# A change to a kernel

A Trainium2 kernel in raw Bass. Each change is traced through the code before it is run; then its result is given, and at the end why.

## The inputs

From the reference program:

~~~python
kernel_name = 'mk_adaln_d1_jaxref_r4_f7cf9a'
~~~

The reference program's inputs, by name, type and shape:

~~~text
L0_attn_x: float32 [4, 1024, 512]
L0_attn_ln1_g: float32 [512]
L0_attn_ln1_b: float32 [512]
L0_attn_ln2_g: float32 [512]
L0_attn_ln2_b: float32 [512]
L0_attn_tm_w: float32 [512]
L0_attn_tm_u: float32 [512]
L0_attn_tm_mu_r: float32 [512]
L0_attn_tm_mu_k: float32 [512]
L0_attn_tm_mu_v: float32 [512]
L0_attn_tm_Wr: float32 [512, 512]
L0_attn_tm_Wk: float32 [512, 512]
L0_attn_tm_Wv: float32 [512, 512]
L0_attn_tm_Wout: float32 [512, 512]
L0_attn_cm_mu_r: float32 [512]
L0_attn_cm_mu_k: float32 [512]
L0_attn_cm_Wr: float32 [512, 512]
L0_attn_cm_Wk: float32 [512, 512]
L0_attn_cm_Wv: float32 [512, 512]
L0_ffn_Wr: float32 [8, 512]
L0_ffn_Wg: float32 [8, 352, 512]
L0_ffn_Wu: float32 [8, 352, 512]
L0_ffn_Wd: float32 [8, 512, 352]
L0_ffn_Wsg: float32 [704, 512]
L0_ffn_Wsu: float32 [704, 512]
L0_ffn_Wsd: float32 [512, 704]
L0_c: float32 [4, 512]
L0_wmod: float32 [512, 3072]
~~~

## The kernel

This version passes the check below. Parts that the changes do not touch are left out, as marked.

~~~python
from contextlib import ExitStack
import concourse.bass as bass
from concourse import mybir
ALU = mybir.AluOpType
ACT = mybir.ActivationFunctionType
AX = mybir.AxisListType
F32 = mybir.dt.float32
F32R = mybir.dt.float32r
I32 = mybir.dt.int32
P = 128
D = 512
C = D // P
B, T = 4, 1024
N = B * T
# ... lines 15 to 20 stand in the diff
        self.sem = sem
# ... lines 22 to 27 stand in the diff
        self.p = offset % 2
        self.n = offset if pair is None else 2 * pair + offset
# ... lines 30 to 37 stand in the diff
    for t in range(-lead, low):
        body(Tile(None, t, count))
    with eng.Fori(0, (high - low) // 2) as k:
        for j in range(2):
            body(Tile(k, low + j, count))
    for t in range(high, count + lag):
        body(Tile(None, t, count))
def build(nc, io, out):
    x_d = io["x"].rearrange("b t d -> (b t) d")
    out_d = out.rearrange("b t d -> (b t) d")
    def scratch(name, shape, dt=F32):
        return nc.dram_tensor(name, shape, dt).ap()
    mod_d = scratch("mod_rows", [B, 6 * D])
    h_d = scratch("h_rows", [N, D])
    o_d = scratch("timemix_rows", [N, D])
# ... lines 53 to 58 stand in the diff
            return at.enter_context(nc.sbuf_tensor(name, shape, dt))
        def sem(name):
            return ctx.enter_context(nc.semaphore(name))
        def pair_of_sems(name):
            return [sem(f"{name}{p}") for p in range(2)]
        def steps(name, *names):
            return Steps(sem(name), *names)
        def flat(ap):
            return ap.rearrange("p a b -> p (a b)")
        psum = [ctx.enter_context(nc.psum_tensor(f"bank{i}", [P, D], F32)) for i in range(8)]
        ident = sb("ident", [P, P])
# ... lines 70 to 74 left out
        G1, B1, G2, B2, MUR, MUK, MUV, MUR2, MUK2 = range(9)
        logits = sb("logits", [P, NT, 8])
        wrt = sb("wrt", [P, C, 8])
# ... lines 78 to 91 stand in the diff
            mod1 = sb("mod1", [P, B, 2, D], at=a1)
            x_t = sb("x_t", [P, 2, D], at=a1)
            st1 = sb("st1", [P, 2, 6], at=a1)
# ... lines 95 to 121 left out
        with ExitStack() as a2:
# ... lines 123 to 143 left out
            x2r_t = sb("x2r_t", [P, 2, D], at=a2)
            xr_t = sb("xr_t", [P, 2, D], at=a2)
# ... lines 146 to 151 stand in the diff
        w_in = pair_of_sems("w_in")
        mod_out = sem("mod_out")
        mod1_in = sem("mod1_in")
        mod2_in = sem("mod2_in")
        x_in = pair_of_sems("x_in")
        h_out = pair_of_sems("h_out")
        o_out = pair_of_sems("o_out")
        h_in = pair_of_sems("h_in")
        o_in = pair_of_sems("o_in")
        x2_out = pair_of_sems("x2_out")
        x2_in = pair_of_sems("x2_in")
# ... lines 163 to 168 stand in the diff
        mod_mm = sem("mod_mm")
        mod_vec = sem("mod_vec")
# ... lines 171 to 173 left out
        ln_vec = steps("ln_vec", "x_stats", "x_moments", "xhat", "scaled", "h", "h_stats", "h_moments", "hhat")
# ... lines 175 to 194 left out
        post2_act = steps("post2_act", "sr2", "relu", "k2")
        tk_pe = steps("tk_pe", "turned", "cv")
        tk_act = steps("tk_act", "k2_hi")
        tk_vec = steps("tk_vec", "k2_lo")
        fin_vec = steps("fin_vec", "y", "gated", "stats", "moments", "xhat", "scaled", "h3")
        fin_pool = steps("fin_pool", "x3", "xres", "var", "rstd")
# ... lines 201 to 206 stand in the diff
            chunks = len(act_hi)
            for i in range(chunks):
                pe.matmul(acc, act_hi[i], w_hi[i], start=(i == 0), stop=False)
                pe.matmul(acc, act_hi[i], w_lo[i], start=False, stop=False)
                last = pe.matmul(acc, act_lo[i], w_hi[i], start=False, stop=(i == chunks - 1))
            return last
        def chunks_of(ap, n=C):
            return [ap[:, c, :] for c in range(n)]
        def turn(pe, bank, rows):
            for c in range(C):
                last = pe.transpose(bank[:, c * P:(c + 1) * P], rows[:, c * P:(c + 1) * P], ident[:])
            return last
        def bank_chunks(bank):
            return bank[:].rearrange("p (c t) -> p c t", c=C)
        PS_R, PS_K, PS_V, PS_O, PS_T1, PS_TR = psum[0:6]
        PS_R2, PS_K2, PS_CV, PS_T2, PS_TK, PS_T3, PS_LG = psum[0:7]
        def wait_a1(eng):
            for p in range(2):
                eng.wait_ge(h_out[p], 16 * (NT // 2))
# ... lines 226 to 241 stand in the diff
            names = ["ln1_g", "ln1_b", "ln2_g", "ln2_b", "mu_r", "mu_k", "mu_v", "mu_r2", "mu_k2"]
            sp.dma_start(cT[:], io["cT"].rearrange("(c p) b -> p c b", p=P)).then_inc(wmod_in, 16)
            for c in range(C):
                sp.dma_start(wmod[:, c, :], io["wmod"].rearrange("(c p) n -> p c n", p=P)[:, c, :]).then_inc(wmod_in, 16)
            for i, name in enumerate(names):
                sp.dma_start(vecs[:, i, :], io[name].rearrange("(c p) -> p c", p=P),
                             allow_slow_non_contiguous=True).then_inc(vec_in, 16)
            sp.dma_start(wrt[:], io["wrT"].rearrange("(c p) e -> p c e", p=P)).then_inc(vec_in, 16)
# ... lines 250 to 262 left out
            def load_x(t):
                row = sp.snap(t.n * P) if t.pair is not None else t.n * P
# ... lines 265 to 267 left out
            def store_h(t):
                row = sp.snap(t.n * P) if t.pair is not None else t.n * P
# ... lines 270 to 284 left out
            def load_ho(t):
                row = sp.snap(t.n * P) if t.pair is not None else t.n * P
# ... lines 287 to 291 left out
            def store_x2(t):
                row = sp.snap(t.n * P) if t.pair is not None else t.n * P
                sp.wait_ge(*x2_pool.done(t.n, "x2"))
                sp.dma_start(x2_d[bass.ds(row, P), :], x2_t[:, t.p, :]).then_inc(x2_out[t.p], 16)
            def load_fin(t):
                row = sp.snap(t.n * P) if t.pair is not None else t.n * P
# ... lines 298 to 303 left out
            def store_xres(t):
                row = sp.snap(t.n * P) if t.pair is not None else t.n * P
                sp.wait_ge(*fin_pool.done(t.n, "xres"))
                sp.dma_start(xres_d[bass.ds(row, P), :], xr_t[:, t.p, :]).then_inc(xres_out[t.p], 16)
            def store_h3(t):
                row = sp.snap(t.n * P) if t.pair is not None else t.n * P
                sp.wait_ge(*fin_vec.done(t.n, "h3"))
                sp.dma_start(h3_d[bass.ds(row, P), :], h3_t[:, t.p, :]).then_inc(h3_out[t.p], 16)
            def a2_step(t):
                for stage_of, shift in ((store_x2, -3), (store_xres, 2), (store_h3, 2), (load_ho, -5), (load_fin, 0)):
                    s = t.back(shift)
# ... lines 315 to 326 stand in the diff
            pool.wait_ge(const_pool, 2)
            pool.affine_select(out=ident[:], in_=ident[:], compare_op=ALU.not_equal, fill=1.0, base=0,
                               pattern=[[-1, P]], channel_multiplier=1).then_inc(const_ready, 1)
            pool.tensor_scalar(keep[:], keep_i[:], 0.0, None, ALU.is_gt).then_inc(const_ready, 1)
            pool.wait_ge(const_ready, CONSTS)
            def x_rstd(t):
                pool.wait_ge(*ln_vec.done(t.n, "x_moments"))
                pool.tensor_tensor(var1[:, 0:1], mv1[:, t.p, 1:2], eps[:], ALU.add).then_inc(ln_pool.sem, 1)
# ... lines 335 to 381 left out
            def rstd_3(t):
                pool.wait_ge(*fin_vec.done(t.n, "moments"))
                pool.tensor_tensor(var2[:, 1:2], mv3[:, t.p, 1:2], eps[:], ALU.add).then_inc(fin_pool.sem, 1)
                pool.wait_ge(*fin_pool.done(t.n, "var"))
                pool.tensor_tensor(rstd3[:, t.p, :], var2[:, 1:2], minus_half[:], ALU.pow).then_inc(fin_pool.sem, 1)
            def a2_step(t):
                for stage_of, shift in ((x3, 2), (rstd_2, -2), (xres, 2), (diff_2, -1), (x2, -3), (rstd_3, 2)):
                    s = t.back(shift)
# ... lines 390 to 397 stand in the diff
                act.wait_ge(w_in[i % 2], 16 * (i // 2) + 16)
                if w == W2[0]:
                    act.wait_ge(mod_mm, 6)
                act.activation(flat(hi[w][:]), stage[i % 2][:], ACT.Copy).then_inc(wsplit_hi, 1)
            act.wait_ge(vec_in, 160)
            act.activation(wrt_hi[:], wrt[:], ACT.Copy).then_inc(wsplit_hi, 1)
            def h1T_of(t):
                act.wait_ge(*t1_pe.done(t.n, "turned"))
                if t.back(1).real():
                    act.wait_ge(*mix_vec.done(t.back(1).n, "first_col"))
                for c in range(C):
                    last = act.activation(h1T[:, t.p, c, 1:P + 1], PS_T1[:, c * P:(c + 1) * P], ACT.Identity,
# ... lines 410 to 473 left out
            def h3hi(t):
                if t.back(1).real():
                    act.wait_ge(*t3_pe.done(t.back(1).n, "logits"))
                act.wait_ge(*t3_pe.done(t.n, "turned"))
                act.activation(flat(h3_hi[:]), PS_T3[:], ACT.Copy).then_inc(t3_act.sem, 1)
            def a2_step(t):
                for stage_of, shift in ((k2hi, 1), (sr2_of, 0), (h2T_of, -1), (mix2_hi, -1), (k2_of, 0), (h3hi, 3)):
                    s = t.back(shift)
# ... lines 482 to 487 stand in the diff
            MOD_ORDER = [SA, CA, SB, CB, GA, GB]
            step = 0
            for i, m in enumerate(MOD_ORDER):
                dve.wait_ge(mod_mm, 6)
                if m in (GA, GB):
                    dve.wait_ge(mod_vec, step)
                    dve.tensor_scalar(gate_sign, psum[m][0:B, :], 0.0, 2.0, ALU.is_ge, ALU.mult).then_inc(mod_vec, 1)
                    dve.tensor_scalar(gate_neg, psum[m][0:B, :], -1.0, 0.25, ALU.mult, ALU.max).then_inc(mod_vec, 1)
# ... lines 496 to 663 left out
            def h3_of(t):
                batch = t.n // TPB
# ... lines 666 to 683 left out
            def logits_out(t):
                dve.wait_ge(*t3_pe.done(t.n, "logits"))
                dve.tensor_scalar(logits[:, bass.ds(t.n, 1), :].rearrange("p a e -> p (a e)"), PS_LG[:, 0:8], 1.0, None,
                                  ALU.mult).then_inc(t3_vec.sem, 1)
            def a2_step(t):
                for stage_of, shift in ((y_of, 2), (stats_2, -2), (k2lo, 1), (gated, 2), (moments_2, -2),
                                        (first_col_2, -1), (mixes_2, -1), (stats_3, 2), (mix_lo_2, -1), (moments_3, 2),
                                        (xhat_2, -2), (h3_of, 2), (h3lo, 3), (logits_out, 3)):
                    s = t.back(shift)
# ... lines 693 to 698 stand in the diff
            for m in range(6):
                for c in range(C):
                    last = pe.matmul(psum[m][0:B, :], cT[:, c, :], wmod[:, c, m * D:(m + 1) * D], start=(c == 0),
                                     stop=(c == C - 1))
                last.then_inc(mod_mm, 1)
# ... lines 704 to 777 left out
            def router(t):
                if t.back(1).real():
                    pe.wait_ge(*t3_vec.done(t.back(1).n, "copied"))
                pe.wait_ge(*t3_vec.done(t.n, "h3_lo"))
                product(pe, PS_LG[:, 0:8], chunks_of(h3_hi), chunks_of(h3_lo), chunks_of(wrt_hi),
                        chunks_of(wrt_lo)).then_inc(t3_pe.sem, 1)
            def a2_step(t):
                for stage_of, shift in ((r2, 0), (tk, 1), (t2, -1), (t3, 3), (k2, 0), (cv, 1), (router, 3)):
                    s = t.back(shift)
# ... lines 787 to 792 stand in the diff
    from concourse.bass_utils import run_bass_kernel_spmd as run
    def a(name):
        return np.asarray(inputs["L0_" + name])
    arrays = {"x": a("attn_x"), "cT": a("c").T, "wmod": a("wmod"), "u": a("attn_tm_u"), "wrT": a("ffn_Wr").T}
    for mine, name in (("ln1_g", "ln1_g"), ("ln1_b", "ln1_b"), ("ln2_g", "ln2_g"), ("ln2_b", "ln2_b"),
                       ("mu_r", "tm_mu_r"), ("mu_k", "tm_mu_k"), ("mu_v", "tm_mu_v"), ("mu_r2", "cm_mu_r"),
                       ("mu_k2", "cm_mu_k")):
        arrays[mine] = a("attn_" + name)
# ... lines 801 to 806 stand in the diff
          for name, v in arrays.items()}
    out = nc.dram_tensor("out", (B, T, D), F32, kind="ExternalOutput").ap()
    build(nc, io, out)
    r = run(nc, [{"in_" + name: v for name, v in arrays.items()}], core_ids=[0])
    return r.results[0]["out"]
~~~

## The check

Each version is built for the chip and then run in the instruction-level simulator with its race detector on. The run must end, and the outputs must be finite and agree with the reference within bounds. A version can fail by a data race, a semaphore race, a deadlock, NaN or inf, wrong values, a read of memory that it has not written, or a refusal by the build. The simulator fills memory that was never written with NaN and refuses most reads of bytes that still belong to an earlier tile. The race detector takes semaphore waits and drains, with what follows from them, as order. Queue order serves between TensorE's matmuls and transposes, except in the row-tile case below; on another engine it does not order a compute instruction's write after an earlier compute instruction's read, whatever the distance. It also counts as data races, when nothing orders them, two engines on one PSUM bank and 32-partition quadrant, reads included; two matmuls from different row tiles of one tiling mode into one bank and quadrant; and two Pool instructions in which different Q7 cores both read or both write the same 16 partitions, the cores being counted from each operand's start partition. A wait on an engine's compute instruction covers its earlier compute instructions. Most reads of SBUF or PSUM bytes last written under another tensor's name are refused, padding included.

## Change 1, to the kernel above

~~~diff
--- before.py
+++ after.py
@@ -15,6 +15,13 @@
 NT = N // P
 TPB = T // P
 EPS = 1e-5
+E = 8
+F = 352
+FK = -(-F // P)
+GU = 2 * F
+RAW = C * GU + FK * D
+R = 2 * P
+NJ = (2 * N + E * (R - 1)) // R
 LN_1E8 = 18.420680743952367
 class Steps:
     def __init__(self, sem, *names):
@@ -22,6 +29,11 @@
         self.at = {name: i + 1 for i, name in enumerate(names)}
     def done(self, n, name):
         return self.sem, n * len(self.at) + self.at[name]
+class Apart:
+    def __init__(self, sem, prefix, *names):
+        self.sem_of = {name: sem(f"{prefix}_{name}") for name in names}
+    def done(self, n, name):
+        return self.sem_of[name], n + 1
 class Tile:
     def __init__(self, pair, offset, count):
         self.pair, self.offset, self.count = pair, offset, count
@@ -30,8 +42,15 @@
         self.half = offset // 2 if pair is None else pair + offset // 2
     def back(self, d):
         return Tile(self.pair, self.offset - d, self.count)
+    def unit(self, half):
+        return Unit(2 * self.n + half, half)
     def real(self):
         return self.pair is not None or 0 <= self.offset < self.count
+class Unit:
+    def __init__(self, n, half):
+        self.n, self.half = n, half
+    def back(self, d):
+        return Unit(self.n - d, (self.half - d) % 2)
 def sweep(eng, count, lead, lag, body):
     low = lag + 2 + lag % 2
     high = count - lead - (count - lead) % 2
@@ -53,6 +72,9 @@
     x2_d = scratch("x2_rows", [N, D])
     xres_d = scratch("xres_rows", [N, D])
     h3_d = scratch("h3_rows", [N, D])
+    base_d = scratch("base_rows", [N, D])
+    xs_d = scratch("expert_in_rows", [NJ * R, D])
+    ys_d = scratch("expert_out_rows", [NJ * R, D])
     ctx = ExitStack()
     with ctx:
         def sb(name, shape, dt=F32, at=ctx):
@@ -78,14 +100,16 @@
         wrt_hi = sb("wrt_hi", [P, C, 8], F32R)
         wrt_lo = sb("wrt_lo", [P, C, 8], F32R)
         bridge_col = sb("bridge_col", [P, 1])
+        zero_rows = sb("zero_rows", [P, D])
         W1 = ["r", "k", "v", "o"]
         W2 = ["r2", "k2", "v2"]
         hi, lo = {}, {}
+        mixing = ctx.enter_context(ExitStack())
         for w in W1:
-            hi[w], lo[w] = sb(f"w_{w}_hi", [P, C, D], F32R), sb(f"w_{w}_lo", [P, C, D], F32R)
+            hi[w], lo[w] = sb(f"w_{w}_hi", [P, C, D], F32R, mixing), sb(f"w_{w}_lo", [P, C, D], F32R, mixing)
         with ExitStack() as first:
             wmod = sb("wmod", [P, C, 6 * D], at=first)
-        region2 = ctx.enter_context(ExitStack())
+        region2 = mixing.enter_context(ExitStack())
         for w in W2:
             hi[w], lo[w] = sb(f"w_{w}_hi", [P, C, D], F32R, region2), sb(f"w_{w}_lo", [P, C, D], F32R, region2)
         with ExitStack() as a1:
@@ -146,6 +170,56 @@
             h3_t = sb("h3_t", [P, 2, D], at=a2)
             h3_hi = sb("h3_hi", [P, C, P], F32R, a2)
             h3_lo = sb("h3_lo", [P, C, P], F32R, a2)
+        mixing.close()
+        gu_hi, gu_lo, dn_hi, dn_lo = [], [], [], []
+        def expert_weights(i, at):
+            gu_hi.append(sb(f"gu{i}_hi", [P, C, GU], F32R, at))
+            gu_lo.append(sb(f"gu{i}_lo", [P, C, GU], F32R, at))
+            dn_hi.append(sb(f"dn{i}_hi", [P, FK, D], F32R, at))
+            dn_lo.append(sb(f"dn{i}_lo", [P, FK, D], F32R, at))
+        raw = [sb(f"raw{i}", [P, RAW]) for i in range(2)]
+        ex_x = sb("ex_x", [P, 2, D])
+        ex_x_hi = sb("ex_x_hi", [P, 2, C, P], F32R)
+        ex_x_lo = sb("ex_x_lo", [P, 2, C, P], F32R)
+        sg_t = sb("sg_t", [P, F])
+        hid = sb("hid", [P, 2, FK * P])
+        hid_hi = sb("hid_hi", [P, FK, P], F32R)
+        hid_lo = sb("hid_lo", [P, FK, P], F32R)
+        y_rows = sb("y_rows", [P, 2, D])
+        sc_t = [y_rows[:, i, :] for i in range(2)]
+        w1 = sb("w1", [P, NT, 1])
+        w2 = sb("w2", [P, NT, 1])
+        slots = sb("slots", [P, 2, NT], I32)
+        eid = sb("eid", [P, NJ], I32)
+        expert_weights(2, ctx)
+        with ExitStack() as before_experts:
+            at = before_experts
+            mod3 = sb("mod3", [P, B, D], at=at)
+            base_t = sb("base_t", [P, 2, D], at=at)
+            xres_t = sb("xres_t", [P, 2, D], at=at)
+            route = {name: sb("route_" + name, [P, NT, E], at=at) for name in
+                     ("ex", "sc", "oh1", "oh2", "tmp", "both", "cur", "nxt", "pos")}
+            row = {name: sb("route_" + name, [P, NT, 1], at=at) for name in ("mx", "sum", "rec", "pick", "s1", "s2")}
+            iota_e = sb("iota_e", [P, NT, E], at=at)
+            iota_ei = sb("iota_ei", [P, NT, E], I32, at)
+            count = {name: sb("route_" + name, [P, 1, E], at=at) for name in ("total", "padded", "end", "end2", "start")}
+            count_i = sb("count_i", [P, E], I32, at)
+            first_row = sb("first_row", [P, NJ, E], at=at)
+            first_row_i = sb("first_row_i", [P, NJ, E], I32, at)
+            below = sb("below", [P, NJ, E], at=at)
+            eid_f = sb("eid_f", [P, NJ, 1], at=at)
+            earlier = sb("earlier", [P, P], at=at)
+            ones = sb("ones", [P, P], at=at)
+        expert_weights(3, ctx)
+        with ExitStack() as at:
+            cb_gb = sb("cb_gb", [P, B, D], at=at)
+            cb_base = sb("cb_base", [P, 2, D], at=at)
+            cb_y1 = sb("cb_y1", [P, 2, D], at=at)
+            cb_y2 = sb("cb_y2", [P, 2, D], at=at)
+            cb_out = sb("cb_out", [P, 2, D], at=at)
+        for i in range(2):
+            expert_weights(i, ctx)
+        gu_hi, gu_lo, dn_hi, dn_lo = (w[2:] + w[:2] for w in (gu_hi, gu_lo, dn_hi, dn_lo))
         vec_in = sem("vec_in")
         wmod_in = sem("wmod_in")
         u_in = sem("u_in")
@@ -163,6 +237,21 @@
         xr_in = pair_of_sems("xr_in")
         xres_out = pair_of_sems("xres_out")
         h3_out = pair_of_sems("h3_out")
+        zero_out = sem("zero_out")
+        raw_in = pair_of_sems("raw_in")
+        mod3_in = sem("mod3_in")
+        sx_in = pair_of_sems("sx_in")
+        sr_in = pair_of_sems("sr_in")
+        base_out = pair_of_sems("base_out")
+        sc_in = pair_of_sems("sc_in")
+        sc_out = pair_of_sems("sc_out")
+        ex_in = pair_of_sems("ex_in")
+        ys_out = pair_of_sems("ys_out")
+        gb_in = sem("gb_in")
+        cb_in = pair_of_sems("cb_in")
+        y1_in = pair_of_sems("y1_in")
+        y2_in = pair_of_sems("y2_in")
+        final_out = pair_of_sems("final_out")
         const_pool = sem("const_pool")
         const_ready = sem("const_ready")
         silu_c = sem("silu_c")
@@ -201,6 +290,32 @@
         t3_pe = steps("t3_pe", "turned", "logits")
         t3_act = steps("t3_act", "h3_hi")
         t3_vec = steps("t3_vec", "h3_lo", "copied")
+        zeroed = sem("zeroed")
+        ex_const_i = sem("ex_const_i")
+        ex_const = sem("ex_const")
+        pad_ready = sem("pad_ready")
+        route_vec = sem("route_vec")
+        route_exp = sem("route_exp")
+        route_pe = sem("route_pe")
+        route_done = sem("route_done")
+        sh_split_hi = sem("sh_split_hi")
+        sh_split_lo = sem("sh_split_lo")
+        shx_pe = steps("shx_pe", "turned")
+        shx_act = steps("shx_act", "hi")
+        shx_vec = steps("shx_vec", "lo")
+        shu_pe = Apart(sem, "shu_pe", "up", "turned", "down")
+        shu_act = steps("shu_act", "silu", "hid_hi")
+        shu_vec = Apart(sem, "shu_vec", "hid", "hid_lo")
+        base_vec = steps("base_vec", "gated", "base")
+        rx_pe = steps("rx_pe", "turned")
+        rx_act = steps("rx_act", "hi")
+        rx_vec = steps("rx_vec", "lo")
+        ru_pe = Apart(sem, "ru_pe", "up", "turned", "down")
+        ru_act = steps("ru_act", "silu", "hid_hi")
+        ru_vec = Apart(sem, "ru_vec", "hid", "hid_lo", "y")
+        rw_hi_act = steps("rw_hi_act", "gu_hi", "dn_hi")
+        rw_lo_vec = steps("rw_lo_vec", "gu_lo", "dn_lo")
+        cb_vec = steps("cb_vec", "first", "both", "gated", "out")
         ORDER = W1 + W2
         NW = len(ORDER)
         def product(pe, acc, act_hi, act_lo, w_hi, w_lo):
@@ -226,16 +341,37 @@
                 eng.wait_ge(o_out[p], 16 * (NT // 2))
         MOD_DONE = 14
         CONSTS = 5
+        ROUTE_BOTH = 17
         def bridge(dve, reached):
             dve.wait_ge(*reached)
             dve.tensor_copy(bridge_col[:], eps[:])
-        def finish_sync(sp):
-            sp.wait_ge(*fin_vec.done(NT - 1, "h3"))
+        def flat_of(weights, t):
+            return flat(weights[2 + t.p][:])
+        def scatter(pool, n):
+            pool.wait_ge(sc_in[n % 2], 16 * (n // 2) + 16)
+            for k in range(2):
+                pool.indirect_dma_start(xs_d, bass.IndirectOffsetOnAxis(ap=slots[:, k, n:n + 1], axis=0),
+                                        sc_t[n % 2], None).then_inc(sc_out[n % 2], 16)
+        def load_raw(sp, i, gu_rows, dn_rows):
+            whole = FK - 1
+            sp.dma_start(raw[i][:, 0:C * GU], gu_rows).then_inc(raw_in[i], 16)
+            sp.dma_start(raw[i][:, C * GU:C * GU + whole * D].rearrange("p (k d) -> p k d", k=whole),
+                         dn_rows[0:whole * P, :].rearrange("(k p) d -> p k d", p=P)).then_inc(raw_in[i], 16)
+            sp.dma_start(raw[i][0:F - whole * P, C * GU + whole * D:RAW], dn_rows[whole * P:F, :]).then_inc(raw_in[i], 16)
+        def wait_a2(eng):
+            eng.wait_ge(*t3_vec.done(NT - 1, "copied"))
             for p in range(2):
-                sp.wait_ge(xres_out[p], 16 * (NT // 2))
-                sp.wait_ge(h3_out[p], 16 * (NT // 2))
-            sp.dma_start(out_d, xres_d).then_inc(vec_in, 16)
-            sp.wait_ge(vec_in, 176)
+                eng.wait_ge(xres_out[p], 16 * (NT // 2))
+                eng.wait_ge(h3_out[p], 16 * (NT // 2))
+        def wait_shared(eng):
+            for p in range(2):
+                eng.wait_ge(base_out[p], 16 * (NT // 2))
+        def wait_routed(eng):
+            for p in range(2):
+                eng.wait_ge(ys_out[p], 16 * NJ)
+        PS_X, PS_G, PS_U, PS_H, PS_RT, PS_Y = psum[0], psum[1:3], psum[3:5], psum[5], psum[6], psum[7]
+        PS_PRE = PS_RT[:, 0:NT * E].rearrange("p (t e) -> p t e", e=E)
+        PS_TOT = PS_RT[:, NT * E:2 * NT * E].rearrange("p (t e) -> p t e", e=E)
         block = ctx.enter_context(nc.Block())
         @block.sync
         def _(sp):
@@ -315,12 +451,84 @@
                     if s.real():
                         stage_of(s)
             sweep(sp, NT, 5, 2, a2_step)
-            finish_sync(sp)
+            wait_a2(sp)
+            for i in range(2):
+                sp.wait_ge(pad_ready, 2)
+                load_raw(sp, i, io["sh_gu"][i], io["sh_dn"][i])
+            for b in range(B):
+                sp.dma_start(mod3[:, b, :], mod_d[b, 5 * D:6 * D].partition_broadcast(P)).then_inc(mod3_in, 16)
+            def load_shared(t):
+                row_of = sp.snap(t.n * P) if t.pair is not None else t.n * P
+                if t.back(2).real():
+                    sp.wait_ge(*shx_pe.done(t.back(2).n, "turned"))
+                sp.dma_start(ex_x[:, t.p, :], h3_d[bass.ds(row_of, P), :]).then_inc(sx_in[t.p], 16)
+                if t.back(2).real():
+                    sp.wait_ge(*base_vec.done(t.back(2).n, "base"))
+                sp.dma_start(xres_t[:, t.p, :], xres_d[bass.ds(row_of, P), :]).then_inc(sr_in[t.p], 16)
+            def store_base(t):
+                row_of = sp.snap(t.n * P) if t.pair is not None else t.n * P
+                sp.wait_ge(*base_vec.done(t.n, "base"))
+                sp.dma_start(base_d[bass.ds(row_of, P), :], base_t[:, t.p, :]).then_inc(base_out[t.p], 16)
+            def shared_step(t):
+                for stage_of, shift in ((store_base, 2), (load_shared, -2)):
+                    st = t.back(shift)
+                    if st.real():
+                        stage_of(st)
+            sweep(sp, NT, 2, 2, shared_step)
+            sp.wait_ge(route_done, 1)
+            def load_expert(t):
+                e = sp.value_load(eid[0:1, bass.ds(t.n, 1)], min_val=0, max_val=E - 1)
+                if t.back(2).real():
+                    sp.wait_ge(*rw_lo_vec.done(t.back(2).n, "dn_lo"))
+                else:
+                    sp.wait_ge(sh_split_lo, 4)
+                load_raw(sp, t.p, io["ex_gu"][bass.ds(e, 1)].rearrange("a p c -> (a p) c"),
+                         io["ex_dn"][bass.ds(e, 1)].rearrange("a f d -> (a f) d"))
+            def load_rows(t):
+                for half in range(2):
+                    u = t.unit(half)
+                    row_of = sp.snap(u.n * P) if t.pair is not None else u.n * P
+                    if t.back(1).real():
+                        sp.wait_ge(*rx_pe.done(u.back(2).n, "turned"))
+                    sp.dma_start(ex_x[:, half, :], xs_d[bass.ds(row_of, P), :]).then_inc(ex_in[half], 16)
+            for t in (Tile(None, j, NJ) for j in range(2)):
+                load_expert(t)
+            for p in range(2):
+                sp.wait_ge(sc_out[p], 32 * (NT // 2))
+            wait_shared(sp)
+            def routed_step(t):
+                if t.back(-1).real():
+                    load_rows(t.back(-1))
+                if t.real() and t.back(-2).real():
+                    load_expert(t.back(-2))
+            sweep(sp, NJ, 2, 0, routed_step)
+            wait_routed(sp)
+            for b in range(B):
+                sp.dma_start(cb_gb[:, b, :], mod_d[b, 5 * D:6 * D].partition_broadcast(P)).then_inc(gb_in, 16)
+            def load_base(t):
+                row_of = sp.snap(t.n * P) if t.pair is not None else t.n * P
+                if t.back(2).real():
+                    sp.wait_ge(*cb_vec.done(t.back(2).n, "out"))
+                sp.dma_start(cb_base[:, t.p, :], base_d[bass.ds(row_of, P), :]).then_inc(cb_in[t.p], 16)
+            def store_out(t):
+                row_of = sp.snap(t.n * P) if t.pair is not None else t.n * P
+                sp.wait_ge(*cb_vec.done(t.n, "out"))
+                sp.dma_start(out_d[bass.ds(row_of, P), :], cb_out[:, t.p, :]).then_inc(final_out[t.p], 16)
+            def combine_step(t):
+                for stage_of, shift in ((store_out, 1), (load_base, -2)):
+                    st = t.back(shift)
+                    if st.real():
+                        stage_of(st)
+            sweep(sp, NT, 2, 1, combine_step)
+            for p in range(2):
+                sp.wait_ge(final_out[p], 16 * (NT // 2))
+            sp.wait_ge(zero_out, 16)
         @block.gpsimd
         def _(pool):
             pool.memset(ident[:], 0.0).then_inc(const_pool, 1)
             pool.iota(keep_i[:].rearrange("p (t c) -> p t c", c=C), [[0, NT // TPB], [1, TPB], [0, C]], base=0,
                       channel_multiplier=0).then_inc(const_pool, 1)
+            pool.memset(zero_rows[:], 0.0).then_inc(zeroed, 1)
             pool.memset(eps[:], EPS).then_inc(const_ready, 1)
             pool.memset(minus_half[:], -0.5).then_inc(const_ready, 1)
             pool.memset(h1T[:, 1, :, P:P + 1], 0.0).then_inc(const_ready, 1)
@@ -390,8 +598,37 @@
                     if s.real():
                         stage_of(s)
             sweep(pool, NT, 3, 2, a2_step)
+            wait_a2(pool)
+            pool.iota(iota_ei[:], [[0, NT], [1, E]], base=-E, channel_multiplier=0).then_inc(ex_const_i, 1)
+            pool.iota(first_row_i[:], [[R, NJ], [0, E]], base=0, channel_multiplier=0).then_inc(ex_const_i, 1)
+            pool.memset(ones[:], 1.0).then_inc(ex_const_i, 1)
+            pool.wait_ge(ex_const_i, 3)
+            pool.tensor_copy(iota_e[:], iota_ei[:]).then_inc(ex_const, 1)
+            pool.tensor_copy(first_row[:], first_row_i[:]).then_inc(ex_const, 1)
+            pool.affine_select(out=earlier[:], in_=ones[:], compare_op=ALU.is_gt, fill=0.0, base=0,
+                               pattern=[[1, P]], channel_multiplier=-1).then_inc(ex_const, 1)
+            pool.wait_ge(route_done, 1)
+            pool.wait_ge(zero_out, 16)
+            for n in range(NT):
+                if n >= 2:
+                    pool.wait_ge(sc_out[n % 2], 32 * (n // 2))
+                pool.dma_start(sc_t[n % 2], h3_d[n * P:(n + 1) * P, :]).then_inc(sc_in[n % 2], 16)
+                if n >= 1:
+                    scatter(pool, n - 1)
+            scatter(pool, NT - 1)
+            wait_routed(pool)
+            for n in range(NT):
+                if n >= 2:
+                    pool.wait_ge(*cb_vec.done(n - 2, "both"))
+                for k, (rows, arrived) in enumerate(((cb_y1, y1_in), (cb_y2, y2_in))):
+                    pool.indirect_dma_start(rows[:, n % 2, :], None, ys_d,
+                                            bass.IndirectOffsetOnAxis(ap=slots[:, k, n:n + 1], axis=0)
+                                            ).then_inc(arrived[n % 2], 16)
         @block.scalar
         def _(act):
+            act.wait_ge(zeroed, 1)
+            act.dma_start(xs_d.rearrange("(p r) d -> p r d", p=P),
+                          zero_rows[:].unsqueeze(1).to_broadcast([P, NJ * R // P, D])).then_inc(zero_out, 16)
             act.wait_ge(wmod_in, 16 * (C + 1))
             act.activation(cT[:], cT[:], ACT.Silu).then_inc(silu_c, 1)
             for i, w in enumerate(ORDER):
@@ -482,6 +719,77 @@
                     if s.real():
                         stage_of(s)
             sweep(act, NT, 1, 3, a2_step)
+            wait_a2(act)
+            act.wait_ge(route_vec, 2)
+            act.activation(route["ex"][:], route["ex"][:], ACT.Exp).then_inc(route_exp, 1)
+            for i in range(2):
+                act.wait_ge(raw_in[i], 48)
+                act.activation(flat(gu_hi[i][:]), raw[i][:, 0:C * GU], ACT.Copy).then_inc(sh_split_hi, 1)
+                act.activation(flat(dn_hi[i][:]), raw[i][:, C * GU:RAW], ACT.Copy).then_inc(sh_split_hi, 1)
+            def hidhi(u, first, pe_steps, act_steps):
+                if not first:
+                    act.wait_ge(*pe_steps.done(u.back(1).n, "down"))
+                act.wait_ge(*pe_steps.done(u.n, "turned"))
+                act.activation(flat(hid_hi[:]), PS_H[:, 0:FK * P], ACT.Copy).then_inc(act_steps.sem, 1)
+            def silu(u, first, pe_steps, act_steps, vec_steps):
+                if not first:
+                    act.wait_ge(*vec_steps.done(u.back(1).n, "hid"))
+                act.wait_ge(*pe_steps.done(u.n, "up"))
+                act.activation(sg_t[:], PS_G[u.half][:, 0:F], ACT.Silu).then_inc(act_steps.sem, 1)
+            def shared_x_hi(t):
+                if t.back(2).real():
+                    act.wait_ge(*shu_pe.done(t.back(2).unit(1).n, "up"))
+                act.wait_ge(*shx_pe.done(t.n, "turned"))
+                act.activation(flat(ex_x_hi[:, t.p]), PS_X[:], ACT.Copy).then_inc(shx_act.sem, 1)
+            def shared_step(t):
+                if t.back(-1).real():
+                    shared_x_hi(t.back(-1))
+                for half in range(2):
+                    before = t if half else t.back(1)
+                    if before.real():
+                        u = before.unit(1 - half)
+                        hidhi(u, not before.back(1).real() and half, shu_pe, shu_act)
+                    if t.real():
+                        silu(t.unit(half), not t.back(1).real() and not half, shu_pe, shu_act, shu_vec)
+            sweep(act, NT, 1, 1, shared_step)
+            wait_shared(act)
+            act.wait_ge(sc_out[0], 32 * (NT // 2))
+            act.wait_ge(sc_out[1], 32 * (NT // 2))
+            def expert_hi(t, part):
+                if part == 0:
+                    if t.back(2).real():
+                        act.wait_ge(*ru_pe.done(t.back(2).unit(1).n, "down"))
+                    act.wait_ge(raw_in[t.p], 48 * t.half + 96)
+                    act.activation(flat_of(gu_hi, t), raw[t.p][:, 0:C * GU], ACT.Copy).then_inc(rw_hi_act.sem, 1)
+                else:
+                    act.activation(flat_of(dn_hi, t), raw[t.p][:, C * GU:RAW], ACT.Copy).then_inc(rw_hi_act.sem, 1)
+            def routed_x_hi(u, first):
+                if not first:
+                    act.wait_ge(*ru_pe.done(u.back(2).n, "up"))
+                act.wait_ge(*rx_pe.done(u.n, "turned"))
+                act.activation(flat(ex_x_hi[:, u.half]), PS_X[:], ACT.Copy).then_inc(rx_act.sem, 1)
+            def store_y(t, half):
+                u = t.unit(half)
+                row_of = act.snap(u.n * P) if t.pair is not None else u.n * P
+                act.wait_ge(*ru_vec.done(u.n, "y"))
+                act.dma_start(ys_d[bass.ds(row_of, P), :], y_rows[:, half, :]).then_inc(ys_out[half], 16)
+            def routed_step(t):
+                for half in range(2):
+                    before = t if half else t.back(1)
+                    after = t.back(-1) if half else t
+                    if t.back(-1).real():
+                        expert_hi(t.back(-1), half)
+                    if half and t.back(-1).real():
+                        routed_x_hi(t.back(-1).unit(0), not t.real())
+                    if not half and t.real():
+                        routed_x_hi(t.unit(1), not t.back(1).real())
+                    if before.real():
+                        hidhi(before.unit(1 - half), not before.back(1).real() and half, ru_pe, ru_act)
+                    if t.real():
+                        silu(t.unit(half), not t.back(1).real() and not half, ru_pe, ru_act, ru_vec)
+                    if t.back(1).real():
+                        store_y(t.back(1), half)
+            sweep(act, NJ, 1, 1, routed_step)
         @block.vector
         def _(dve):
             SA, CA, GA, SB, CB, GB = range(6)
@@ -693,6 +1001,161 @@
                     if s.real():
                         stage_of(s)
             sweep(dve, NT, 2, 3, a2_step)
+            wait_a2(dve)
+            for i in range(2):
+                dve.memset(raw[i][F % P:P, RAW - D:RAW], 0.0).then_inc(pad_ready, 1)
+            dve.memset(hid[:, :, F:FK * P], 0.0).then_inc(pad_ready, 1)
+            taken = [0]
+            def link(instruction):
+                taken[0] += 1
+                instruction.then_inc(route_vec, 1)
+                dve.wait_ge(route_vec, taken[0])
+            def over_e(ap):
+                return ap.to_broadcast([P, NT, E])
+            link(dve.tensor_reduce(row["mx"][:, :, 0], logits[:], AX.X, ALU.max))
+            link(dve.tensor_tensor(route["ex"][:], logits[:], over_e(row["mx"][:]), ALU.subtract))
+            dve.wait_ge(route_exp, 1)
+            link(dve.tensor_reduce(row["sum"][:, :, 0], route["ex"][:], AX.X, ALU.add))
+            link(dve.reciprocal(row["rec"][:], row["sum"][:]))
+            link(dve.tensor_tensor(route["sc"][:], route["ex"][:], over_e(row["rec"][:]), ALU.mult))
+            dve.wait_ge(ex_const, 3)
+            for w, hot in ((w1, "oh1"), (w2, "oh2")):
+                link(dve.tensor_reduce(w[:, :, 0], route["sc"][:], AX.X, ALU.max))
+                link(dve.tensor_tensor(route["tmp"][:], route["sc"][:], over_e(w[:]), ALU.is_equal))
+                link(dve.tensor_tensor(route["tmp"][:], route["tmp"][:], iota_e[:], ALU.mult))
+                link(dve.tensor_reduce(row["pick"][:, :, 0], route["tmp"][:], AX.X, ALU.min))
+                link(dve.tensor_tensor(route[hot][:], iota_e[:], over_e(row["pick"][:]), ALU.is_equal))
+                if hot == "oh1":
+                    link(dve.scalar_tensor_tensor(flat(route["sc"][:]), flat(route["oh1"][:]), -2.0, flat(route["sc"][:]),
+                                                  ALU.mult, ALU.add))
+            link(dve.tensor_tensor(route["both"][:], route["oh1"][:], route["oh2"][:], ALU.add))
+            assert taken[0] == ROUTE_BOTH
+            dve.wait_ge(route_pe, 1)
+            link(dve.tensor_copy(route["cur"][:], PS_TOT))
+            cur, nxt = "cur", "nxt"
+            s = 1
+            while s < NT:
+                link(dve.tensor_copy(route[nxt][:, 0:s, :], route[cur][:, 0:s, :]))
+                link(dve.tensor_tensor(route[nxt][:, s:NT, :], route[cur][:, s:NT, :], route[cur][:, 0:NT - s, :], ALU.add))
+                cur, nxt = nxt, cur
+                s *= 2
+            link(dve.tensor_copy(count["total"][:], route[cur][:, NT - 1:NT, :]))
+            link(dve.tensor_tensor(route["pos"][:], route[cur][:], PS_TOT, ALU.subtract))
+            link(dve.tensor_tensor(route["pos"][:], route["pos"][:], PS_PRE, ALU.add))
+            link(dve.tensor_scalar(count_i[:], flat(count["total"][:]), float(R - 1), None, ALU.add))
+            link(dve.tensor_scalar(count_i[:], count_i[:], -R, None, ALU.bitwise_and))
+            link(dve.tensor_copy(flat(count["padded"][:]), count_i[:]))
+            link(dve.tensor_copy(count["end"][:], count["padded"][:]))
+            cur, nxt = "end", "end2"
+            s = 1
+            while s < E:
+                link(dve.tensor_copy(count[nxt][:, :, 0:s], count[cur][:, :, 0:s]))
+                link(dve.tensor_tensor(count[nxt][:, :, s:E], count[cur][:, :, s:E], count[cur][:, :, 0:E - s], ALU.add))
+                cur, nxt = nxt, cur
+                s *= 2
+            link(dve.tensor_tensor(count["start"][:], count[cur][:], count["padded"][:], ALU.subtract))
+            link(dve.tensor_tensor(route["pos"][:], route["pos"][:], count["start"][:].to_broadcast([P, NT, E]), ALU.add))
+            for k, hot in enumerate(("oh1", "oh2")):
+                link(dve.tensor_tensor(route["tmp"][:], route[hot][:], route["pos"][:], ALU.mult))
+                link(dve.tensor_reduce(row["s1"][:, :, 0], route["tmp"][:], AX.X, ALU.add))
+                link(dve.tensor_copy(slots[:, k, :], row["s1"][:, :, 0]))
+            link(dve.tensor_tensor(below[:], count[cur][:].to_broadcast([P, NJ, E]), first_row[:], ALU.is_le))
+            link(dve.tensor_reduce(eid_f[:, :, 0], below[:], AX.X, ALU.add))
+            link(dve.tensor_scalar(eid_f[:], eid_f[:], float(E - 1), None, ALU.min))
+            dve.tensor_copy(eid[:], eid_f[:, :, 0]).then_inc(route_done, 1)
+            for i in range(2):
+                dve.wait_ge(sh_split_hi, 2 * i + 2)
+                dve.tensor_tensor(flat(gu_lo[i][:]), raw[i][:, 0:C * GU], flat(gu_hi[i][:]).bitcast(F32),
+                                  ALU.subtract).then_inc(sh_split_lo, 1)
+                dve.tensor_tensor(flat(dn_lo[i][:]), raw[i][:, C * GU:RAW], flat(dn_hi[i][:]).bitcast(F32),
+                                  ALU.subtract).then_inc(sh_split_lo, 1)
+            dve.wait_ge(mod3_in, 16 * B)
+            dve.wait_ge(pad_ready, 3)
+            def hid_of(u, pe_steps, act_steps, vec_steps, first):
+                if not first:
+                    dve.wait_ge(*pe_steps.done(u.back(2).n, "turned"))
+                dve.wait_ge(*act_steps.done(u.n, "silu"))
+                dve.tensor_tensor(hid[:, u.half, 0:F], PS_U[u.half][:, 0:F], sg_t[:], ALU.mult).then_inc(vec_steps.sem_of["hid"], 1)
+            def hidlo(u, act_steps, vec_steps):
+                dve.wait_ge(*act_steps.done(u.n, "hid_hi"))
+                dve.tensor_tensor(flat(hid_lo[:]), PS_H[:, 0:FK * P], flat(hid_hi[:]).bitcast(F32),
+                                  ALU.subtract).then_inc(vec_steps.sem_of["hid_lo"], 1)
+            def x_lo(slot, number, act_steps, vec_steps):
+                dve.wait_ge(*act_steps.done(number, "hi"))
+                dve.tensor_tensor(flat(ex_x_lo[:, slot]), PS_X[:], flat(ex_x_hi[:, slot]).bitcast(F32),
+                                  ALU.subtract).then_inc(vec_steps.sem, 1)
+            def base_of(t):
+                batch = t.n // TPB
+                if t.back(2).real():
+                    dve.wait_ge(base_out[t.p], 16 * t.half)
+                dve.wait_ge(*shu_pe.done(t.unit(1).n, "down"))
+                dve.tensor_tensor(base_t[:, t.p, :], PS_Y[:], mod3[:, bass.ds(batch, 1), :].rearrange("p a d -> p (a d)"),
+                                  ALU.mult).then_inc(base_vec.sem, 1)
+                dve.wait_ge(sr_in[t.p], 16 * t.half + 16)
+                dve.wait_ge(*base_vec.done(t.n, "gated"))
+                dve.tensor_tensor(base_t[:, t.p, :], base_t[:, t.p, :], xres_t[:, t.p, :], ALU.add).then_inc(base_vec.sem, 1)
+            def shared_step(t):
+                if t.back(-1).real():
+                    x_lo(t.back(-1).p, t.back(-1).n, shx_act, shx_vec)
+                for half in range(2):
+                    before = t if half else t.back(1)
+                    if before.real():
+                        hidlo(before.unit(1 - half), shu_act, shu_vec)
+                    if t.real():
+                        hid_of(t.unit(half), shu_pe, shu_act, shu_vec, not t.back(1).real())
+                if t.back(1).real():
+                    base_of(t.back(1))
+            sweep(dve, NT, 1, 1, shared_step)
+            wait_shared(dve)
+            for p in range(2):
+                dve.wait_ge(sc_out[p], 32 * (NT // 2))
+            def expert_lo(t, part):
+                w_hi, w_lo = (gu_hi, gu_lo) if part == 0 else (dn_hi, dn_lo)
+                cols = slice(0, C * GU) if part == 0 else slice(C * GU, RAW)
+                dve.wait_ge(*rw_hi_act.done(t.n, "gu_hi" if part == 0 else "dn_hi"))
+                dve.tensor_tensor(flat_of(w_lo, t), raw[t.p][:, cols], flat_of(w_hi, t).bitcast(F32),
+                                  ALU.subtract).then_inc(rw_lo_vec.sem, 1)
+            def y_of_unit(u, t):
+                if t.back(1).real():
+                    dve.wait_ge(ys_out[u.half], 16 * t.n)
+                dve.wait_ge(*ru_pe.done(u.n, "down"))
+                dve.tensor_copy(y_rows[:, u.half, :], PS_Y[:]).then_inc(ru_vec.sem_of["y"], 1)
+            def routed_step(t):
+                for half in range(2):
+                    before = t if half else t.back(1)
+                    if half and t.back(-1).real():
+                        x_lo(0, t.back(-1).unit(0).n, rx_act, rx_vec)
+                    if not half and t.real():
+                        x_lo(1, t.unit(1).n, rx_act, rx_vec)
+                    if before.real():
+                        hidlo(before.unit(1 - half), ru_act, ru_vec)
+                    if t.real():
+                        hid_of(t.unit(half), ru_pe, ru_act, ru_vec, not t.back(1).real())
+                    if t.back(-1).real():
+                        expert_lo(t.back(-1), half)
+                    if before.real():
+                        y_of_unit(before.unit(1 - half), before)
+            sweep(dve, NJ, 1, 1, routed_step)
+            wait_routed(dve)
+            dve.wait_ge(gb_in, 16 * B)
+            def combine(t):
+                batch = t.n // TPB
+                dve.wait_ge(y1_in[t.p], 16 * t.half + 16)
+                if t.back(2).real():
+                    dve.wait_ge(final_out[t.p], 16 * t.half)
+                dve.tensor_scalar(cb_out[:, t.p, :], cb_y1[:, t.p, :], w1[:, bass.ds(t.n, 1), :].rearrange("p a b -> p (a b)"),
+                                  None, ALU.mult).then_inc(cb_vec.sem, 1)
+                dve.wait_ge(y2_in[t.p], 16 * t.half + 16)
+                dve.wait_ge(*cb_vec.done(t.n, "first"))
+                dve.scalar_tensor_tensor(cb_out[:, t.p, :], cb_y2[:, t.p, :], w2[:, bass.ds(t.n, 1), :].rearrange("p a b -> p (a b)"),
+                                         cb_out[:, t.p, :], ALU.mult, ALU.add).then_inc(cb_vec.sem, 1)
+                dve.wait_ge(*cb_vec.done(t.n, "both"))
+                dve.tensor_tensor(cb_out[:, t.p, :], cb_out[:, t.p, :], cb_gb[:, bass.ds(batch, 1), :].rearrange("p a d -> p (a d)"),
+                                  ALU.mult).then_inc(cb_vec.sem, 1)
+                dve.wait_ge(cb_in[t.p], 16 * t.half + 16)
+                dve.wait_ge(*cb_vec.done(t.n, "gated"))
+                dve.tensor_tensor(cb_out[:, t.p, :], cb_out[:, t.p, :], cb_base[:, t.p, :], ALU.add).then_inc(cb_vec.sem, 1)
+            sweep(dve, NT, 0, 0, combine)
         @block.tensor
         def _(pe):
             pe.wait_ge(silu_c, 1)
@@ -787,6 +1250,85 @@
                     if s.real():
                         stage_of(s)
             sweep(pe, NT, 1, 3, a2_step)
+            wait_a2(pe)
+            pe.wait_ge(sh_split_lo, 4)
+            def route_counts():
+                pe.wait_ge(route_vec, ROUTE_BOTH)
+                hot = flat(route["both"][:])
+                pe.matmul(PS_RT[:, 0:NT * E], earlier[:], hot, start=True, stop=True)
+                pe.matmul(PS_RT[:, NT * E:2 * NT * E], ones[:], hot, start=True, stop=True).then_inc(route_pe, 1)
+            def up(u, x_slot, w, first, second, pe_steps, act_steps, vec_steps):
+                if not first and not second:
+                    pe.wait_ge(*vec_steps.done(u.back(2).n, "hid"))
+                for bank, col in ((PS_G[u.half], 0), (PS_U[u.half], F)):
+                    last = product(pe, bank[:, 0:F], chunks_of(ex_x_hi[:, x_slot]), chunks_of(ex_x_lo[:, x_slot]),
+                                   [gu_hi[w][:, c, col:col + F] for c in range(C)],
+                                   [gu_lo[w][:, c, col:col + F] for c in range(C)])
+                last.then_inc(pe_steps.sem_of["up"], 1)
+            def turn_hid(u, first, pe_steps, vec_steps):
+                if not first:
+                    pe.wait_ge(*vec_steps.done(u.back(1).n, "hid_lo"))
+                pe.wait_ge(*vec_steps.done(u.n, "hid"))
+                for c in range(FK):
+                    last = pe.transpose(PS_H[:, c * P:(c + 1) * P], hid[:, u.half, c * P:(c + 1) * P], ident[:])
+                last.then_inc(pe_steps.sem_of["turned"], 1)
+            def down(u, w, start, stop, pe_steps, vec_steps):
+                pe.wait_ge(*vec_steps.done(u.n, "hid_lo"))
+                for c in range(FK):
+                    pe.matmul(PS_Y[:], hid_hi[:, c, :], dn_hi[w][:, c, :], start=start and c == 0, stop=False)
+                    pe.matmul(PS_Y[:], hid_hi[:, c, :], dn_lo[w][:, c, :], start=False, stop=False)
+                    last = pe.matmul(PS_Y[:], hid_lo[:, c, :], dn_hi[w][:, c, :], start=False, stop=stop and c == FK - 1)
+                last.then_inc(pe_steps.sem_of["down"], 1)
+            def turn_shared(t):
+                if t.back(1).real():
+                    pe.wait_ge(*shx_vec.done(t.back(1).n, "lo"))
+                pe.wait_ge(sx_in[t.p], 16 * t.half + 16)
+                turn(pe, PS_X, ex_x[:, t.p, :]).then_inc(shx_pe.sem, 1)
+            def shared_step(t):
+                if t.back(-1).real():
+                    turn_shared(t.back(-1))
+                for half in range(2):
+                    before = t if half else t.back(1)
+                    u = before.unit(1 - half)
+                    if before.real():
+                        turn_hid(u, not before.back(1).real() and half, shu_pe, shu_vec)
+                    if t.real():
+                        if half == 0:
+                            pe.wait_ge(*shx_vec.done(t.n, "lo"))
+                        up(t.unit(half), t.p, half, not t.back(1).real(), False, shu_pe, shu_act, shu_vec)
+                    if before.real():
+                        if half and before.back(1).real():
+                            pe.wait_ge(*base_vec.done(before.back(1).n, "gated"))
+                        down(u, 1 - half, half == 1, half == 0, shu_pe, shu_vec)
+            route_counts()
+            sweep(pe, NT, 1, 1, shared_step)
+            wait_shared(pe)
+            def turn_rows(t, half, first):
+                u = t.unit(half)
+                if not first:
+                    pe.wait_ge(*rx_vec.done(u.back(1).n, "lo"))
+                pe.wait_ge(ex_in[half], 16 * t.n + 16)
+                turn(pe, PS_X, ex_x[:, half, :]).then_inc(rx_pe.sem, 1)
+            def routed_step(t):
+                for half in range(2):
+                    before = t if half else t.back(1)
+                    if half and t.back(-1).real():
+                        turn_rows(t.back(-1), 0, not t.real())
+                    if not half and t.real():
+                        turn_rows(t, 1, False)
+                    u = before.unit(1 - half)
+                    if before.real():
+                        turn_hid(u, not before.back(1).real() and half, ru_pe, ru_vec)
+                    if t.real():
+                        pe.wait_ge(*rx_vec.done(t.unit(half).n, "lo"))
+                        if half == 0:
+                            pe.wait_ge(*rw_lo_vec.done(t.n, "dn_lo"))
+                        up(t.unit(half), half, 2 + t.p, not t.back(1).real(), False, ru_pe, ru_act, ru_vec)
+                    if before.real():
+                        if half == 0 or before.back(1).real():
+                            pe.wait_ge(*ru_vec.done(u.back(1).n, "y"))
+                        down(u, 2 + before.p, True, True, ru_pe, ru_vec)
+            sweep(pe, NJ, 1, 1, routed_step)
 def kernel(**inputs):
     import numpy as np
     import concourse.bacc as bacc
@@ -801,6 +1343,13 @@
     for mine, name in (("w_r", "tm_Wr"), ("w_k", "tm_Wk"), ("w_v", "tm_Wv"), ("w_o", "tm_Wout"), ("w_r2", "cm_Wr"),
                        ("w_k2", "cm_Wk"), ("w_v2", "cm_Wv")):
         arrays[mine] = a("attn_" + name).T
+    def gate_up(gate, up):
+        both = np.concatenate([gate.transpose(0, 2, 1), up.transpose(0, 2, 1)], axis=2)
+        return both.reshape(-1, C, P, GU).transpose(0, 2, 1, 3).reshape(-1, P, C * GU)
+    arrays["sh_gu"] = gate_up(a("ffn_Wsg").reshape(2, F, D), a("ffn_Wsu").reshape(2, F, D))
+    arrays["sh_dn"] = a("ffn_Wsd").T.reshape(2, F, D)
+    arrays["ex_gu"] = gate_up(a("ffn_Wg"), a("ffn_Wu"))
+    arrays["ex_dn"] = a("ffn_Wd").transpose(0, 2, 1)
     arrays = {name: np.ascontiguousarray(v) for name, v in arrays.items()}
     nc = bacc.Bacc("TRN2", target_bir_lowering=False, num_devices=1)
     io = {name: nc.dram_tensor("in_" + name, v.shape, mybir.dt.from_np(v.dtype), kind="ExternalInput").ap()
~~~

### Trace

Step 1. Hunks in order.
- Constants: F=352, FK=3, GU=704, RAW=4·704+3·512=4352, R=256, NJ=(8192+2040)//256=39.
- `Apart`: one semaphore per stage. `Tile.unit` and `Unit` give half-tile numbers.
- DRAM scratch `base_d`, `xs_d`, `ys_d` (9984 rows for the last two).
- SBUF: `zero_rows`. Mixing weights move to `mixing`, closed after a2. Then come `raw`, `ex_x*`, `hid*`, `y_rows` (also `sc_t`), routing tiles, four expert weight sets and combine tiles.
- Semaphores: DMA pairs, routing sems, shx/shu/rx/ru/rw/cb groups.
- Helpers: `scatter`, `load_raw`, `wait_a2`, `wait_shared`, `wait_routed`; banks X=0, G=1,2, U=3,4, H=5, RT=6, Y=7. `finish_sync` goes.
- SP: shared loads, expert loads, row loads, combine loads and stores.
- Pool: zero memset, iotas, scatter and gather loops.
- ACT: zero-fill DMA, Exp, shared splits, silu/hid splits, expert splits, y stores.
- DVE: pads, routing, shared and routed stages, combine.
- PE: routing counts, shared and routed products.
- Host: expert arrays.

Step 2. Space. One expert set is 2·(4·704·4)+2·(3·512·4)=34816 bytes, so four take 139264. `raw` takes 34816. `ex_x`, its hi and lo, `sg_t`, `hid`, its hi and lo, and `y_rows` take 4096+8192+1408+3072+3072+4096=23936. The sum is 198016 against about 208 KiB usable. The persistent tiles left out are not all visible, but those visible are a few KiB. No refusal is shown here.

Step 3. Reuse of the mixing region. `wait_a2` waits for `t3_vec` "copied" of tile 31 and all `xres_out` and `h3_out`. The final logits copy follows the final router product. Does the removed `finish_sync` lose a wait? It waited for h3 and the same two output pairs, and `wait_a2` carries those; the final copy to `out` is replaced by the combine stores. That closes.

Step 4. Pads. `dve.memset(raw[i][F % P:P, RAW - D:RAW], 0.0)` covers partitions 96..127, and the third DMA of `load_raw` fills rows 0..95. SP waits `pad_ready` 2. The increments come in DVE order, so 2 means both raw pads; the third is `hid`, whose readers wait for a later DVE stage. Nothing is left unwritten.

Step 5. Routing on DVE. `link` counts: mx 1, ex 2, sum 3, rec 4, sc 5; first choice five plus the mask gives 11; second choice five gives 16; both gives 17, equal to ROUTE_BOTH. ACT waits `route_vec` 2 and raises `route_exp`. Then comes `dve.wait_ge(route_pe, 1)`. Only `route_counts` in PE raises `route_pe`.

Step 6. Does PE reach `route_counts()`? After the a2 sweep PE runs `wait_a2(pe)`, then `pe.wait_ge(sh_split_lo, 4)`. The call `route_counts()` stands after the function definitions, so its two matmuls follow that wait. Who raises `sh_split_lo`? Only the DVE loop `for i in range(2): dve.wait_ge(sh_split_hi, 2 * i + 2)` with two increments per trip. That loop stands after `dve.tensor_copy(eid[:], eid_f[:, :, 0]).then_inc(route_done, 1)`, which stands after `dve.wait_ge(route_pe, 1)`.
Values: when DVE reaches its wait, `route_vec` is 17, `route_pe` 0, `sh_split_lo` 0. PE needs `sh_split_lo` at 4 and holds the only increment of `route_pe`. Each stream stops before the instruction the other needs. ACT's `sh_split_hi` can reach 4, but this moves neither. No data or schedule alters it: a cycle of two.

Step 7. What else stops with it. SP waits `route_done` after its shared sweep, which itself waits on `shx_pe`. Pool waits `route_done` 1 before scattering. No engine escapes the cycle.

Step 8. The shared sweep, were it reached. PE `down` for unit 1 of tile t−1 waits `hid_lo`; DVE `hidlo` waits ACT `hid_hi`; ACT waits the previous `down`. The first trip: up(0), up(1) after turning unit 0, down(0). `shared_x_hi(t+1)` waits for "up" of tile t−1, unit 1, which PE issues in step t−1, and for `shx_pe` "turned" of tile t+1. PS_Y is restarted only after "gated" of the previous tile. This section flows, with ACT and DVE kept apart on PS_X and PS_H by the hi-then-lo wait, as the Trainium skill's PSUM page requires (two engines must not be on one bank and quadrant together).

Step 9. The routed sweep on ACT. Step t, half 0, starts with `expert_hi(t.back(-1), 0)`, whose wait is `ru_pe.done(t.back(2).unit(1).n, "down")` for tile t+1, thus unit 1 of tile t−1. Later in the same half comes `hidhi(before.unit(1 - half), ...)` for the same unit. At t=1: ACT waits `ru_pe_down` ≥ 2. That second `down` is unit 1, and needs `hid_lo` ≥ 2. DVE's `hidlo` for unit 1 needs `ru_act` ≥ 1·2+2=4. ACT has issued silu(0), hid_hi(0), silu(1), so `ru_act` is 3, and the fourth stands behind the wait. This is a second closed cycle, independent of the first but later.

Step 10. Counters elsewhere. `raw_in[p]` waits 96+48·half: 48 from the shared load, 48 per expert, correct. `ys_out` ends at 16·39 per half. Scatter: n=2 waits 32, n=31 waits 480, and 32·15=480. The SP sweep with count 39, lead 2 has low 2, high 36, tail 36..38, loading expert 38 at t=36. All agree.

Step 11. PS_RT takes two products with `start=True` in one bank. The second clears written bits and not data, and neither accumulates further, so columns 0..255 stay correct. `earlier` is covered for PE by DVE's `ex_const` wait before `route_vec` 17.

Step 12. Weighing. No race was found before the routing section. The cycle between `pe.wait_ge(sh_split_lo, 4)` and `dve.wait_ge(route_pe, 1)` is certain on every schedule and is met first; the ACT cycle in the routed sweep would stop a run that got past it. The forecast is a kernel that never ends.

Verdict before the run: it deadlocks (chance of passing: 2 in 100).

### Result

The version deadlocked.

~~~text
DeadlockException: Deadlock detected!
simulate(): machine quiescent with 22 timeline(s) still parked — deadlock:
  core 0 I-1516: parked on SemWait { wait: SyncWait { sync_type: semaphore, id: 200, ant_name: Some("route_done"), wait_mode: sem_ge_imm, wait_value: Some(1), wait_reg: None }, receive_overhead_ns: 8 }
  core 0 I-2594: parked on SemWait { wait: SyncWait { sync_type: semaphore, id: 203, ant_name: Some("shx_pe"), wait_mode: sem_ge_imm, wait_value: Some(1), wait_reg: None }, receive_overhead_ns: 8 }
  core 0 I-4240: parked on SemWait { wait: SyncWait { sync_type: semaphore, id: 199, ant_name: Some("route_pe"), wait_mode: sem_ge_imm, wait_value: Some(1), wait_reg: None }, receive_overhead_ns: 7 }
[cut]
~~~

## Trying a fix

Step 6 found it: I-4240 is DVE at `route_pe` 1, while PE, likely in the cut part, waits for `sh_split_lo` 4. I-1516 is Pool at `route_done` 1; I-2594 waits for PE's first `shx_pe`. Step 9's routed cycle is mended too.

~~~diff
--- before.py
+++ after.py
@@ -759,8 +759,10 @@
                 if part == 0:
                     if t.back(2).real():
-                        act.wait_ge(*ru_pe.done(t.back(2).unit(1).n, "down"))
+                        act.wait_ge(*ru_pe.done(t.back(2).unit(1).n, "up"))
                     act.wait_ge(raw_in[t.p], 48 * t.half + 96)
                     act.activation(flat_of(gu_hi, t), raw[t.p][:, 0:C * GU], ACT.Copy).then_inc(rw_hi_act.sem, 1)
                 else:
+                    if t.back(2).real():
+                        act.wait_ge(*ru_pe.done(t.back(2).unit(1).n, "down"))
                     act.activation(flat_of(dn_hi, t), raw[t.p][:, C * GU:RAW], ACT.Copy).then_inc(rw_hi_act.sem, 1)
             def routed_x_hi(u, first):
@@ -1252,5 +1254,4 @@
             sweep(pe, NT, 1, 3, a2_step)
             wait_a2(pe)
-            pe.wait_ge(sh_split_lo, 4)
             def route_counts():
                 pe.wait_ge(route_vec, ROUTE_BOTH)
@@ -1302,4 +1303,5 @@
                         down(u, 1 - half, half == 1, half == 0, shu_pe, shu_vec)
             route_counts()
+            pe.wait_ge(sh_split_lo, 4)
             sweep(pe, NT, 1, 1, shared_step)
             wait_shared(pe)
~~~

PE counts before waiting for the splits, so DVE can pass `route_pe`. In the routed sweep the `gu_hi` overwrite needs only "up"; the `dn_hi` overwrite waits for "down" one half later, after ACT has issued that unit's `hid_hi`. DVE's low parts inherit both orders. No count or space changes. A fault in routing values or in the unexecuted combine section remains the main risk. Chance of passing: 80 in 100.

The patched version passed the check.

The run confirms that the patched order ends with values within bounds and no race found; the patched version was not run on a chip. The patch cures both cycles. The shared products keep their wait for `sh_split_lo` 4, and `dn_hi` keeps its wait for "down". The change stays whole. The two hunks around `route_counts` and the `expert_hi` hunk were run together, so neither is proven alone. No further place shows the slip.

## Why change 1 failed

An engine stream stops at an unmet wait, so an increment behind it never fires; this follows from the code. The Trainium skill's debugging page names unsatisfiable semaphore waits as a cause of hangs. Before the change neither stream had these waits. The second cycle obeys the same rule: a wait may not stand ahead of work that its raiser needs. The `gu_hi` overwrite needs only "up". A chip would hang too (not run).

The trace in hindsight. The forecast of a deadlock was right, and by the true cause. Steps 5 and 6 decided it and hold. The space sum in step 2 rests partly on left-out persistent tiles; the simulator starting at all settles that the build accepted the kernel. Step 9 also recounts: at t=1 ACT has raised `ru_act` to 3, `hidlo` of unit 1 needs 4, and "down" of that unit stands behind it. The failing run stopped before that sweep, so it does not show this cycle. The patched version removes it by splitting the wait in `expert_hi`, and its run passes through the sweep.

To carry over. When a new phase adds cross-engine waits, list for each wait the instruction that raises it and what stands before that instruction in its own stream. Check above all a wait placed ahead of work that the raising engine itself needs.
